# A change to a kernel

A Trainium2 kernel in raw Bass. Each change is traced through the code before it is run; then its result is given, and at the end why.

## The inputs

From the reference program:

~~~python
kernel_name = 'mk_gnn_preln_d4_gnn_r8_953ea3'
~~~

The reference program's inputs, by name, type and shape:

~~~text
x: float32 [12500, 16]
src: int32 [400000]
dst: int32 [400000]
edge_attr_8: float32 [400000, 8]
node_vec1: float32 [12500, 1]
L0_gnn_W1: float32 [16, 96]
L0_gnn_a_src1: float32 [3, 32]
L0_gnn_a_dst1: float32 [3, 32]
L0_gnn_b1: float32 [96]
L0_gnn_W2: float32 [96, 32]
L0_gnn_a_src2: float32 [1, 32]
L0_gnn_a_dst2: float32 [1, 32]
L0_gnn_b2: float32 [32]
L0_gnn_Wf: float32 [32, 16]
L0_gnn_bf: float32 [16]
L1_gnn_W1: float32 [64, 32]
L1_gnn_b1: float32 [64]
L1_gnn_W2: float32 [16, 64]
L1_gnn_b2: float32 [16]
L2_gnn_W_msg_tp: float32 [16, 8, 16]
L2_gnn_W_msg_lin: float32 [16, 16]
L2_gnn_W_upd_tp: float32 [16, 16, 16]
L2_gnn_W_upd_lin: float32 [16, 16]
L3_gnn_pre_w1: float32 [16, 256]
L3_gnn_pre_b1: float32 [256]
L3_gnn_pre_w2: float32 [256, 256]
L3_gnn_pre_b2: float32 [256]
L3_gnn_conv_w: float32 [256, 256]
L3_gnn_conv_b: float32 [256]
L3_gnn_post_w1: float32 [512, 256]
L3_gnn_post_b1: float32 [256]
L3_gnn_post_w2: float32 [256, 16]
L3_gnn_post_b2: float32 [16]
~~~

## The kernel

This version passes the check below. Parts that the changes do not touch are left out, as marked.

~~~python
from contextlib import ExitStack
import concourse.bass as bass
from concourse import mybir
# ... lines 4 to 9 stand in the diff
ds = bass.ds
P = 128
N = 12500
E = 400000
D = 16
EP = E // P
NT = -(-N // P)
NP = NT * P
CH = 125
NCH = EP // CH
SUB = 25
FULL = N // NT
REST = N - FULL * NT
BIG = 1e30
HID = 256
ACCS = 5
MT2 = 40
# ... lines 27 to 32 stand in the diff
    return ap.to_broadcast(shape)
class Chain:
    def __init__(self, eng, sem, base=0):
        self.eng, self.sem, self.base, self.n = eng, sem, base, 0
    def __call__(self, ins):
        ins.then_inc(self.sem, 1)
        self.n += 1
        self.eng.wait_ge(self.sem, self.base + self.n)
def chunks(eng, count, peel, body, ring=2, tail=0):
    assert (count - peel - tail) % ring == 0
    for k in range(peel):
        body(k, k % ring)
    with eng.Fori(0, (count - peel - tail) // ring) as i:
        for j in range(ring):
            body(i * ring + (peel + j), (peel + j) % ring)
    for k in range(count - tail, count):
        body(k, k % ring)
def held(eng, *values):
    return [v if isinstance(v, int) else eng.snap(v) for v in values]
def first(k, n):
    return isinstance(k, int) and k < n
class Kernel:
# ... lines 55 to 58 left out
    def sb(self, name, shape, dt=F32, ctx=None):
        self.uid += 1
        return (ctx or self.ctx).enter_context(self.nc.sbuf_tensor(f"{name}_{self.uid}", shape, dt))
    def ps(self, name, shape, ctx):
        self.uid += 1
        return ctx.enter_context(self.nc.psum_tensor(f"{name}_{self.uid}", shape, F32))
    def sem(self, name, ctx):
        self.uid += 1
        s = ctx.enter_context(self.nc.semaphore(f"{name}_{self.uid}"))
        if s.num in self.sem_seen:
            self.sem_old.append(s)
        self.sem_seen.add(s.num)
        return s
# ... lines 72 to 80 left out
    def dram(self, name, shape, dt=F32):
        return self.nc.dram_tensor(name, shape, dt, kind="Internal").ap()
    def setup(self):
        nc, t = self.nc, self.t
        sb = self.sb
# ... lines 86 to 92 stand in the diff
        self.end_i = sb("end_i", [P, NT], I32)
        self.start_i = sb("start_i", [P, NT], I32)
# ... lines 95 to 101 left out
        self.tail = sb("last_rows", [P, HID])
        self.counts = sb("counts", [P, NT])
        self.order_w = sb("order_weights", [P, 3])
# ... lines 105 to 110 stand in the diff
        self.acc_pe = self.dram("acc_matmul", (NP, D))
        self.acc = [self.dram(f"acc{i}", (NP + P, D)) for i in range(ACCS)]
        with ExitStack() as c:
# ... lines 114 to 121 left out
            s_in, s_dve, s_pool, s_pe = (self.sem(x, c) for x in ("loaded", "dve_done", "pool_done", "pe_done"))
            s_z, s_x, s_samp, s_prep = (self.sem(x, c) for x in ("zeroed", "x_loaded", "samples_written", "prepared"))
# ... lines 124 to 129 stand in the diff
                def _(sp):
                    sp.dma_start(dsti[:], t["dst"].rearrange("(p c) -> p c", p=P)).then_inc(s_in, 16)
                    sp.dma_start(self.sidx[:], t["src"].rearrange("(p c) -> p c", p=P)).then_inc(s_in, 16)
                    sp.wait_ge(s_dve, 2)
# ... lines 134 to 152 left out
                def _(v):
                    v.memset(self.X[:], 0.0).then_inc(s_dve, 1)
                    v.memset(zer[:], 0.0).then_inc(s_dve, 1)
                    v.wait_ge(s_in, 32)
# ... lines 157 to 163 stand in the diff
                    v.wait_ge(s_pool, 5)
# ... lines 165 to 170 stand in the diff
                    pe.wait_ge(s_dve, 3)
                    pe.matmul(pq[:, 0:P], bcast(dstf[:, 0:1], [P, P]), self.ident[:], start=True, stop=True)
                    pe.matmul(pq[:, P:2 * P], bcast(dstf[:, EP - 1:EP], [P, P]), self.ident[:], start=True, stop=True).then_inc(s_pe, 1)
# ... lines 174 to 177 left out
            part = sb("part", [P, NT + 1], F32, c)
# ... lines 179 to 185 left out
            pos = sb("pos", [P, NT], F32, c)
# ... lines 187 to 192 stand in the diff
            wm, wb = sb("column_masks", [P, 3], F32, c), sb("powers", [P, 4], F32, c)
            wi = sb("power_bits", [P, 2], I32, c)
            with self.block() as block:
# ... lines 196 to 275 left out
                def _(pe):
# ... lines 277 to 294 stand in the diff
                    for s in range(3):
# ... lines 296 to 337 left out
    def linear(self, X, K, W, M, Y, bias=None, add=False):
        nc = self.nc
        C, GT = {16: (7, 14), 32: (2, 14), 48: (2, 2)}.get(K, (1, 7))
        groups, turns = NT // GT, GT // C
        KC, MC = C * K, C * M
# ... lines 343 to 417 left out
    def table(self, T, width, tab, starts=None, col=0, w=0):
# ... lines 419 to 435 left out
    def fixup(self, rows, W, tail, heads=0):
# ... lines 437 to 445 left out
            M = sb("maxima", [P, 1 + P])
            T = sb("scratch", [P, P])
            U = sb("scratch2", [P, P])
            neg = sb("neg", [P, P])
# ... lines 450 to 537 left out
    def node_rows(self, rows, R, Y):
        nc = self.nc
        with ExitStack() as c:
            s_g = self.dsem("node_rows")
            with self.block() as block:
                @block.gpsimd
                def _(g):
                    for i in range(NT):
# ... lines 546 to 570 stand in the diff
            s_st = [sem(f"starts_in{b}") for b in range(2)]
            s_g = [self.dsem(f"gathered{b}") for b in range(2)]
            s_o = [sem(f"rows_out{b}") for b in range(2)]
            s_used, s_v, s_e, s_x, s_done, s_pass = (sem(x) for x in (
# ... lines 575 to 579 left out
            HG, HR, HC = 5, 4, 60
# ... lines 581 to 587 left out
            OL = [sb(f"low_onehot{b}", [P, HG, P], BF16) for b in range(HR)]
            OH = [sb(f"high_onehot{b}", [P, HG, NT], BF16) for b in range(HR)]
# ... lines 590 to 625 stand in the diff
                        w(v.tensor_copy(lowf, low))
                        w(v.tensor_scalar(low, idx, 7, None, ALU.logical_shift_right))
                        w(v.tensor_copy(highf, low))
                    def onehots(ob, a):
                        v.tensor_tensor(OL[ob][:], bcast(io[:].unsqueeze(1), [P, HG, P]),
                                        bcast(LOf[:, a:a + HG].unsqueeze(2), [P, HG, P]), ALU.is_equal)
                        v.tensor_tensor(OH[ob][:], bcast(io[:, 0:NT].unsqueeze(1), [P, HG, NT]),
                                        bcast(HIf[:, a:a + HG].unsqueeze(2), [P, HG, NT]), ALU.is_equal).then_inc(s_oh, 1)
                    if part == 0:
                        each = lambda t: t[:].rearrange("p (k c) -> p k c", c=HG)
                        src_bits(w0, self.sidx[:].rearrange("p (k c) -> p k c", c=CH)[:, :, 2 * HC:CH], each(LO), each(LOf), each(HIf))
                        for q in range(EARLY):
# ... lines 638 to 654 stand in the diff
                        w(v.tensor_copy(ST[0][:, 0, :], D0[:, ad_col:ad_col + heads]) if first(k, 1) else
                          v.tensor_copy(M[:, :, 0:1], last_m[:].unsqueeze(2)))
                        for h in range(heads):
# ... lines 658 to 664 stand in the diff
                        if first(k, 1):
                            v.tensor_copy(M[:, :, 0:1], last_m[:].unsqueeze(2))
                        for h in range(heads):
                            ins = v.tensor_tensor_scan(M[:, h, 1:1 + CH], ng, EE[:, h, :], last_m[:, h:h + 1], ALU.add, ALU.max)
                        w(ins)
                        w(v.tensor_tensor(XD[:], M[:, :, 0:CH], bcast(ng.unsqueeze(1), [P, heads, CH]), ALU.add))
# ... lines 671 to 720 stand in the diff
                    @block.vector
# ... lines 722 to 728 stand in the diff
                    @block.vector
                    def _(v):
                        v.tensor_tensor(self.counts[:], self.counts[:], hp[:, 0:NT], ALU.add).then_inc(s1, 1)
                        v.wait_ge(s2, 1)
                        v.tensor_copy(cT[0:NT, :], hp[0:NT, P:2 * P]).then_inc(s1, 1)
# ... lines 734 to 738 left out
                    def _(sp):
                        sp.wait_ge(s1, 2)
                        sp.dma_start(hd.rearrange("(a b) -> a b", b=P), cT[0:NT, :]).then_inc(s3, 16)
                        sp.wait_ge(s3, 16)
# ... lines 743 to 748 stand in the diff
# ... lines 749 to 753 left out
            x = sb("exps", [P, 2, NT, heads])
# ... lines 755 to 800 left out
    def layer0(self):
        nc, t = self.nc, self.t
        F2 = 32
        with ExitStack() as c:
# ... lines 805 to 844 left out
            S1 = sb("S1", [P, NT, 3 * D])
            with ExitStack() as c2:
# ... lines 847 to 850 left out
                with self.block() as block:
                    @block.vector
                    def _(v):
                        v.tensor_copy(T1[:, :, 0:3], Y[:, :, 0:3])
# ... lines 855 to 861 stand in the diff
            S2 = S1[:].rearrange("p t f -> p (t f)")[:, 0:NT * F2].rearrange("p (t f) -> p t f", f=F2)
            with ExitStack() as c2:
                T2 = self.sb("T2", [P, NT, F2 + 2], F32, c2)
                with ExitStack() as c3:
                    Y1 = self.sb("Y1", [P, NT, 96], F32, c3)
                    self.linear(S1, 3 * D, W1b[:], 96, Y1, bias=b1[:])
# ... lines 868 to 874 stand in the diff
                @block.vector
                def _(v):
                    v.tensor_tensor(S2, S2, bcast(b2[:].unsqueeze(1), [P, NT, F2]), ALU.add).then_inc(s_b, 1)
# ... lines 878 to 885 left out
        sb, sem = (lambda n, s, d=F32: self.sb(n, s, d, c)), (lambda n: self.sem(n, c))
# ... lines 887 to 893 left out
        o.s_eq, o.s_sum, o.s_sv, o.s_ixs, o.s_chunk, o.s_pass, o.s_sp = (sem(x) for x in (
            "equality_ready", "sums_ready", "sums_copied", "sum_rows_ready", "chunk_added", "pool_passed", "rows_passed"))
# ... lines 896 to 901 left out
        at, used = held(sp, k * CH + j * o.width * ACCS, k * o.sums + self.row_groups(o, j - 2))
# ... lines 903 to 905 left out
        src = self.src_rows.rearrange("(o c) p -> o c p", o=1)[:, ds(at, n * ACCS), :]
# ... lines 907 to 916 left out
        j, at = g // o.width, g % o.width * ACCS
# ... lines 918 to 924 left out
    def tile_buffers(self, c, o, mt, onehot, lanes=2):
        sb, sem = (lambda n, s, d=F32: self.sb(n, s, d, c)), (lambda n: self.sem(n, c))
        o.mt, o.OW, o.ring, o.lanes = mt, onehot, len(onehot), lanes
        o.LOI = sb("src_bits", [P, mt], I32)
        o.LO = [sb(f"src_row{b}", [P, mt]) for b in range(2)]
        o.H8 = sb("src_lane", [P, mt])
# ... lines 931 to 941 left out
    def src_bits(self, v, w, o, src, b):
        w(v.tensor_copy(o.LOI[:], src))
        w(v.tensor_scalar(o.LOI[:], o.LOI[:], 7, None, ALU.bitwise_and))
        w(v.tensor_copy(o.H8[:], o.LOI[:]))
        w(v.tensor_copy(o.LOI[:], src))
        w(v.tensor_scalar(o.LOI[:], o.LOI[:], 3, None, ALU.logical_shift_right))
        w(v.tensor_copy(o.LO[b][:], o.LOI[:]))
    def lanes(self, v, w, o):
        w(v.tensor_tensor(o.E8[:], bcast(self.iota_f[:, 0:8].unsqueeze(1), [P, o.mt, 8]),
                          bcast(o.H8[:].unsqueeze(2), [P, o.mt, 8]), ALU.is_equal))
# ... lines 952 to 981 left out
        for part in range(PARTS):
# ... lines 983 to 1038 left out
    def sum_accumulators(self, A, parts, clear, rows=None, Y=None):
# ... lines 1040 to 1154 left out
    def sheaf_edges(self, rows, W1z, W2b, b1, b2):
# ... lines 1156 to 1159 left out
        with ExitStack() as c:
# ... lines 1161 to 1169 left out
            Q = sb("products", [P, CH, 2 * D])
# ... lines 1171 to 1213 left out
            with self.block() as block:
                @block.sync
                def _(sp):
                    def load(k, b):
                        at, before, last = held(sp, k * CH, k - 1, k * 1)
                        if not first(k, 2):
                            sp.wait_ge(s_used, before)
                        sp.dma_start(IX[b][:], srcv[:, ds(at, CH)]).then_inc(s_ix[b], 16)
                        if not first(k, 1):
                            sp.wait_ge(s_stu, last)
                        sp.dma_start(ST[:], stv[:, ds(at, CH), :]).then_inc(s_st, 16)
                    def step(k, b):
                        for j in range(o.loads):
                            if j == 2 and not (isinstance(k, int) and k == NCH - 1):
                                load(k + 1, 1 - b)
                            self.rows_in(sp, o, k, b, j)
# ... lines 1230 to 1352 left out
                def _(v):
# ... lines 1354 to 1361 left out
                    def compute(k, b):
# ... lines 1363 to 1373 left out
                        for f in range(D):
                            ins = v.tensor_tensor_scan(XY[:, 0:CH, D + f], sm, ST[:, :, 1 + f], DL[1 - b][:, f:f + 1], ALU.mult, ALU.add)
# ... lines 1376 to 1382 stand in the diff
                        self.src_bits(v, w, o, srcc[:, SC:CH], b)
                        w(v.tensor_scalar(o.LN[b][:], o.LO[b][:], -1.0, None, ALU.mult))
                        v.sem_inc(o.s_lo, 1)
# ... lines 1386 to 1459 left out
    def layer2(self):
# ... lines 1461 to 1463 left out
        with ExitStack() as c:
# ... lines 1465 to 1491 left out
            with ExitStack() as c2:
                A = self.sb("src_sums", [P, NT, D], F32, c2)
                B = self.sb("messages", [P, NT, D], F32, c2)
                OP = self.sb("outer", [P, NT, P], F32, c2)
                U = self.sb("update", [P, NT, D], F32, c2)
# ... lines 1497 to 1521 left out
    def message_edges(self, Wm, NE_):
        nc = self.nc
        W = D + 1
        norm = (D * NE_) ** -0.5
        with ExitStack() as c:
# ... lines 1527 to 1532 stand in the diff
            D0 = sb("first_dst_rows", [P, W])
# ... lines 1534 to 1547 left out
            s_in = [sem(f"inputs_in{b}") for b in range(2)]
            s_used, s_v, s_pm, s_t, s_pt, s_m, s_ms = (sem(x) for x in (
                "inputs_used", "dve_chain", "outer_ready", "transposed", "transposed_copied", "message_ready", "message_copied"))
            s_d0 = self.dsem("first_dst_in")
            GR, GS = -(-CH // 4), o.sums
# ... lines 1553 to 1558 stand in the diff
                def _(sp):
                    def load(k, b, used):
                        at, before = held(sp, k * CH, used)
                        if not first(k, 2):
                            sp.wait_ge(s_used, before)
# ... lines 1564 to 1569 stand in the diff
                                load(k + 1, 1 - b, k * 1)
                            self.rows_in(sp, o, k, b, j)
# ... lines 1572 to 1607 left out
                    def products(k, b):
                        for s in range(GR + 1):
                            if s < GR:
                                transposes(k, b, s)
                            if s >= 1:
                                second(k, b, s - 1)
                            for g in range(GS):
                                if need[g] + 2 == s:
                                    sums(k, g)
                            if s >= 1 and not first(k, 1):
                                for i in tiles[s - 1]:
                                    self.tile_sum(pe, o, k - 1, 1 - b, i)
# ... lines 1620 to 1640 left out
                    def step(k, b):
                        for s in range(GR + 1):
                            if s < GR:
                                n = min(4, CH - 4 * s)
                                r = (b + s) % 2
                                a.wait_ge(s_t, k * GR + (s + 1))
                                if not first(k, 1) or s >= 2:
                                    a.wait_ge(s_m, k * GR + (s - 1))
                                nc.scalar.activation(PT[r][:, 0:n * P], tp[r][:, 0:n * P], ACT.Copy).then_inc(s_pt, 1)
                            if s >= 1:
                                silu(k, s - 1)
                            for g in range(GS):
                                if need[g] + 2 == s:
                                    sums_out(k, b, g)
                            if s < GR and not first(k, 1):
                                if s == 0:
                                    a.wait_ge(o.s_lo, k * 1)
                                for i in tiles[s]:
                                    self.onehot_act(a, o, k - 1, 1 - b, i)
# ... lines 1660 to 1664 left out
                def _(v):
                    w0 = Chain(v, s_v)
# ... lines 1667 to 1669 left out
# ... lines 1670 to 1683 stand in the diff
                        for f in range(D):
                            ins = v.tensor_tensor_scan(XF[b][:, :, f], sm, ST[b][:, :, 1 + f], XF[1 - b][:, CH - 1, f:f + 1], ALU.mult, ALU.add)
# ... lines 1686 to 1781 left out
            s_sp = sem("sp_passed")
# ... lines 1783 to 1883 left out
        RING = 4
        count = EP // SUB
# ... lines 1886 to 1902 left out
                    def load(k, b):
                        at, stored, done = held(sp, k * SUB, turn(k, b, 32) - 32, k - (RING - 2))
                        if not first(k, RING):
                            sp.wait_ge(s_o[b], stored)
                            sp.sem_inc(s_sp, 1)
                            sp.wait_ge(s_done, done)
                            sp.sem_inc(s_sp, 1)
                        sp.dma_start(IX[b][:], srcv[:, ds(at, SUB)]).then_inc(s_ix[b], 16)
# ... lines 1911 to 1966 left out
            s_sp = sem("sp_passed")
# ... lines 1968 to 1974 left out
                    def load(g, i):
                        at, used = held(sp, g * 1, g - 1)
                        if not first(g, 2):
                            sp.wait_ge(s_1, used)
                            sp.sem_inc(s_sp, 1)
                        sp.dma_start(HD[i][:].rearrange("p m n -> p (m n)").unsqueeze(1), hidv[:, ds(at, 1), :]).then_inc(s_hd[i], 16)
# ... lines 1981 to 2087 left out
~~~

## The check

Each version is built for the chip and then run in the instruction-level simulator with its race detector on. The run must end, and the outputs must be finite and agree with the reference within bounds. A version can fail by a data race, a semaphore race, a deadlock, NaN or inf, wrong values, a read of memory that it has not written, or a refusal by the build. The simulator fills memory that was never written with NaN and refuses most reads of bytes that still belong to an earlier tile.

## Change 1, to the kernel above

~~~diff
--- before.py
+++ after.py
@@ -4,6 +4,7 @@
 F32 = mybir.dt.float32
 I32 = mybir.dt.int32
 BF16 = mybir.dt.bfloat16
+F16 = mybir.dt.float16
 ALU = mybir.AluOpType
 ACT = mybir.ActivationFunctionType
 AX = mybir.AxisListType
@@ -27,6 +28,8 @@
 MT = 55
 PARTS = 3
 Q8 = NP // 8
+CODES = -(-Q8 // P)
+BLK = 4
 EQC = CH - MT2
 assert EP * P == E and NCH * CH == EP and EQC % ACCS == 0 and MT >= MT2 and (CH - MT) % ACCS == 0
 def bcast(ap, shape):
@@ -86,7 +89,6 @@
         self.ident = sb("ident", [P, P])
         self.lower = sb("lower", [P, P])
         self.same = sb("same", [P, EP])
-        self.srcf = sb("srcf", [P, EP])
         self.sidx = sb("sidx", [P, EP], I32)
         self.X = sb("X", [P, NT, D])
         self.H = sb("H", [P, NT, D])
@@ -105,6 +107,7 @@
         self.order_t = sb("order_tests", [P, 3])
         self.iota_f = sb("iota_f", [P, P])
         self.src_rows = self.dram("src_rows", (EP, P))
+        self.code_rows = self.dram("src_code_rows", (EP, 2 * P), F16)
         self.starts3 = self.dram("starts3", (E + NP, 3))
         self.starts1 = self.dram("starts1", (E + NP, 1))
         self.starts17 = self.dram("starts17", (E + NP, D + 1))
@@ -124,6 +127,8 @@
             pq = self.ps("bc", [P, 512], c)
             NB = EP // SUB
             samp = sb("samp", [P, NB], F32, c)
+            bits = sb("src_bits", [P, EP], I32, c)
+            srcf, codef, lanef = (sb(n, [P, EP], F32, c) for n in ("srcf", "src_code", "src_lane"))
             samples = self.dram("samples", (P, NB))
             with self.block() as block:
                 @block.sync
@@ -157,7 +162,7 @@
                     v.tensor_copy(dstf[:], dsti[:]).then_inc(s_dve, 1)
                     v.wait_ge(s_dve, 3)
                     v.tensor_copy(samp[:], dstf[:, 0:EP:SUB]).then_inc(s_dve, 1)
-                    v.tensor_copy(self.srcf[:], self.sidx[:])
+                    v.tensor_copy(srcf[:], self.sidx[:])
                     v.tensor_copy(self.dst0_i[:], dsti[:, 0:1])
                     v.memset(self.same[:, 0:1], 0.0)
                     v.tensor_tensor(self.same[:, 1:EP], dstf[:, 1:EP], dstf[:, 0:EP - 1], ALU.is_equal)
@@ -165,6 +170,13 @@
                     v.tensor_copy(self.iota_f[:], ifi[:])
                     v.tensor_copy(io[:], ioi[:])
                     v.tensor_copy(pf[:], pi[:]).then_inc(s_dve, 1)
+                    v.tensor_scalar(bits[:], self.sidx[:], 3, None, ALU.logical_shift_right).then_inc(s_dve, 1)
+                    v.wait_ge(s_dve, 6)
+                    v.tensor_copy(codef[:], bits[:]).then_inc(s_dve, 1)
+                    v.wait_ge(s_dve, 7)
+                    v.tensor_scalar(bits[:], self.sidx[:], 7, None, ALU.bitwise_and).then_inc(s_dve, 1)
+                    v.wait_ge(s_dve, 8)
+                    v.tensor_copy(lanef[:], bits[:]).then_inc(s_dve, 1)
                 @block.tensor
                 def _(pe):
                     pe.wait_ge(s_pool, 7)
@@ -187,6 +199,7 @@
             s_v, s_i, s_g2u = (self.sem(x, c) for x in ("dve_chain", "indices", "samples_used"))
             s_g2, s_g3 = self.dsem("samples_in"), self.dsem("edges_in")
             turned = [sb(f"src_turned{i}", [P, P], F32, c) for i in range(2)]
+            turned16 = [sb(f"src_code_turned{i}", [P, 2, P], F16, c) for i in range(2)]
             tps = [self.ps(f"src_turned_ps{i}", [P, 512], c) for i in range(2)]
             s_tp, s_tc = self.sem("src_turned", c), self.sem("src_turned_copied", c)
             s_to = [self.sem(f"src_rows_out{i}", c) for i in range(2)]
@@ -277,18 +290,24 @@
                     for k in range(NCH):
                         if k >= 2:
                             pe.wait_ge(s_tc, k - 1)
-                        pe.transpose(tps[k % 2][0:CH, 0:P], self.srcf[:, k * CH:(k + 1) * CH], self.ident[:]).then_inc(s_tp, 1)
+                        for i, values in enumerate((srcf, codef, lanef)):
+                            last = pe.transpose(tps[k % 2][0:CH, i * P:(i + 1) * P], values[:, k * CH:(k + 1) * CH], self.ident[:])
+                        last.then_inc(s_tp, 1)
                 @block.scalar
                 def _(a):
                     for k in range(NCH):
                         a.wait_ge(s_tp, k + 1)
                         if k >= 2:
-                            a.wait_ge(s_to[k % 2], 16 * (k // 2))
-                        nc.scalar.activation(turned[k % 2][0:CH, :], tps[k % 2][0:CH, 0:P], ACT.Copy).then_inc(s_tc, 1)
+                            a.wait_ge(s_to[k % 2], 32 * (k // 2))
+                        nc.scalar.activation(turned[k % 2][0:CH, :], tps[k % 2][0:CH, 0:P], ACT.Copy)
+                        nc.scalar.activation(turned16[k % 2][0:CH, :, :], tps[k % 2][0:CH, P:3 * P].rearrange("p (a b) -> p a b", b=P),
+                                             ACT.Copy).then_inc(s_tc, 1)
                         a.wait_ge(s_tc, k + 1)
                         a.dma_start(self.src_rows[k * CH:(k + 1) * CH, :], turned[k % 2][0:CH, :]).then_inc(s_to[k % 2], 16)
+                        a.dma_start(self.code_rows[k * CH:(k + 1) * CH, :],
+                                    turned16[k % 2][0:CH, :, :].rearrange("p a b -> p (a b)")).then_inc(s_to[k % 2], 16)
                     for i in range(2):
-                        a.wait_ge(s_to[i], 16 * ((NCH + 1 - i) // 2))
+                        a.wait_ge(s_to[i], 32 * ((NCH + 1 - i) // 2))
                 @block.gpsimd
                 def _(g):
                     g.wait_ge(s_i, 1)
@@ -546,25 +565,41 @@
                         g.indirect_dma_start(Y[:, i, :], None, rows, bass.IndirectOffsetOnAxis(
                             ap=self.end_i[:, i:i + 1], axis=0)).then_inc(s_g, 16)
                     g.wait_ge(s_g, 16 * NT)
-    def gat_edges(self, tab, WT, heads, F, starts, rows, ad_col, part):
+    def gat_edges(self, tab, WT, heads, F, starts, rows, ad_col, part, spare, load_alpha):
         nc = self.nc
         W = heads * (F + 1)
         R = W + heads
+        HF = heads + F
+        PX = (36, 20)[part]
+        PC = CH - PX
+        NB = PX // BLK
+        HALVES = 8 * F // P
+        LPH = 8 // HALVES
+        RING = (3, 2)[part]
+        FH = 16
+        units = heads * F // FH
+        assert NB * BLK == PX and (2 * NB) % RING == 0
         with ExitStack() as c:
             sb, sem = (lambda n, s, d=F32: self.sb(n, s, d, c)), (lambda n: self.sem(n, c))
-            by_head = lambda t, n: t[:, 0:heads * n].rearrange("p (h c) -> p h c", h=heads)
-            neg = sb("neg", [P, EP])
+            by_head = lambda t, n: t.rearrange("p (h c) -> p h c", h=heads)
+            neg = [sb(f"neg{b}", [P, CH]) for b in range(2)]
             IX = [sb(f"src_index{b}", [P, CH], I32) for b in range(2)]
             G = [sb(f"gathered{b}", [P, CH, WT]) for b in range(2)]
             ST = [sb(f"start_values{b}", [P, CH, heads]) for b in range(2)]
-            AD = by_head(self.ps("alpha_dst", [P, 512], c), CH)
+            if heads > 1:
+                banks = [self.ps(n, [P, 512], c) for n in ("alpha_dst", "maxima", "weights")]
+                at = [0, 0, 0]
+            else:
+                banks = [self.ps("alpha_dst_maxima_weights", [P, 512], c)] * 3
+                at = [0, CH, 2 * CH + 1]
+            AD = by_head(banks[0][:, at[0]:at[0] + heads * CH], CH)
             EE = sb("scores", [P, heads, CH])
-            M = by_head(self.ps("maxima", [P, 512], c), 1 + CH)
-            XP = by_head(self.ps("weights", [P, 512], c), CH)
+            M = by_head(banks[1][:, at[1]:at[1] + heads * (1 + CH)], 1 + CH)
+            XP = by_head(banks[2][:, at[2]:at[2] + heads * CH], CH)
             XD = sb("decays", [P, heads, CH])
             last_ad = sb("last_alpha_dst", [P, heads])
             last_m = sb("last_maxima", [P, heads])
-            PR = sb("products", [P, F, CH])
+            PR = sb("products", [P, FH, CH])
             OUT = [sb(f"scanned{b}", [P, CH, R]) for b in range(2)]
             D0 = sb("first_dst_rows", [P, WT])
             s_ix = [sem(f"index_in{b}") for b in range(2)]
@@ -590,36 +625,96 @@
             hp = self.ps("histogram", [P, 512], c)
             s_io, s_oh, s_ohu = (sem(x) for x in ("iota", "onehots_ready", "onehots_used"))
             assert NT * P >= N and NT <= P and GROUPS % HR == 0 and 2 * HC + HG == CH
+            TB = sb("table_parts", [P, PARTS, CODES, 8 * F], BF16)
+            spare_at = CODES * BLK * P // 2
+            CO = [spare[:, 0:spare_at].bitcast(BF16).rearrange("p (t e) -> p t e", e=BLK * P),
+                  sb("code_onehot1", [P, CODES, BLK * P], BF16)[:]]
+            MK = [spare[:, spare_at + i * BLK * P:spare_at + (i + 1) * BLK * P] for i in range(2)]
+            MK += [sb(f"masked{i}", [P, BLK * P])[:] for i in range(2, 2 * HALVES)]
+            TF = OUT[0][:].rearrange("p c r -> p (c r)")[:, 0:CODES * 8 * F].rearrange("p (t x) -> p t x", t=CODES)
+            CR = [sb(f"code_rows{i}", [P, BLK, 2, P], F16) for i in range(RING)]
+            cid, cidi = sb("code_of", [P, CODES]), sb("code_of_int", [P, CODES], I32)
+            hid, hidi = sb("lane_of", [P, HALVES]), sb("lane_of_int", [P, 1], I32)
+            WS = sb("select_weights", [F, HF])
+            SEL = sb("select", [P, HF])
+            REP = spare[0:F, spare_at + 2 * BLK * P:spare_at + 2 * BLK * P + P]
+            gp = [self.ps(f"lanes_ps{i}", [P, 512], c) for i in range(2 * HALVES)]
+            gq = self.ps("picked_ps", [P, 512], c)
+            (s_tz, s_tf, s_tb, s_al, s_se, s_sel, s_og, s_gp, s_mk, s_gq, s_gc, s_sp) = (sem(x) for x in (
+                "table_cleared", "table_in", "table_split", "alpha_in", "select_weights_ready", "select_ready",
+                "codes_ready", "lanes_ready", "masked_ready", "picked_ready", "picked_copied", "sp_passed"))
+            s_cr = [sem(f"code_rows_in{i}") for i in range(RING)]
+            crow = self.code_rows.rearrange("(o c) x -> o c x", o=1)
             with self.block() as block:
                 @block.sync
                 def _(sp):
+                    sp.wait_ge(s_tz, 1)
+                    feat = tab[:, heads:HF]
+                    for t_ in range(CODES):
+                        m = min(P, Q8 - t_ * P)
+                        sp.dma_start(TF[0:m, t_, :].rearrange("p (h f) -> p h f", f=F),
+                                     feat[t_ * 8 * P:(t_ * P + m) * 8, :].rearrange("(p h) f -> p h f", h=8)).then_inc(s_tf, 16)
+                    load_alpha(sp, WS, s_al)
                     def load(k, b):
                         at, used = held(sp, k * CH, k - 1)
                         if not first(k, 2):
                             sp.wait_ge(s_used, used)
+                            sp.sem_inc(s_sp, 1)
                         sp.dma_start(IX[b][:], srcv[:, ds(at, CH)]).then_inc(s_ix[b], 16)
                         sp.dma_start(ST[b][:], stv[:, ds(at, CH), :]).then_inc(s_st[b], 16)
-                    chunks(sp, NCH, 3, load)
+                    def codes(k, b, q):
+                        i = ((1 - b) * NB + q) % RING
+                        at, picked = held(sp, k * CH + PC + q * BLK, (k - 1) * NB + (q - RING + 1))
+                        if not first(k, 2) or q >= RING:
+                            sp.wait_ge(s_mk, picked)
+                            sp.sem_inc(s_sp, 1)
+                        sp.dma_start(CR[i][:].rearrange("p c a e -> p c (a e)"),
+                                     bcast(crow[:, ds(at, BLK), :], [P, BLK, 2 * P])).then_inc(s_cr[i], 16)
+                    def step(k, b):
+                        if not (isinstance(k, int) and k == NCH - 1):
+                            load(k + 1, 1 - b)
+                            for q in range(NB):
+                                codes(k + 1, 1 - b, q)
+                    load(0, 0)
+                    chunks(sp, NCH, 2, step, tail=1)
                 @block.gpsimd
                 def _(g):
                     g.iota(ioi[:], pattern=[[1, P]], base=0, channel_multiplier=0).then_inc(s_io, 1)
+                    g.iota(cidi[:], pattern=[[P, CODES]], base=0, channel_multiplier=1).then_inc(s_io, 1)
+                    g.iota(hidi[:], pattern=[[0, 1]], base=0, channel_multiplier=1).then_inc(s_io, 1)
                     g.indirect_dma_start(D0[:], None, tab, bass.IndirectOffsetOnAxis(ap=self.dst0_i[:], axis=0)).then_inc(s_d0, 16)
                     def gather(k, b):
                         g.wait_ge(s_ix[b], (k - b) * 8 + 16)
                         g.sem_inc(s_pass, 1)
-                        for j in range(CH):
+                        for j in range(CH if first(k, 1) else PC):
                             g.indirect_dma_start(G[b][:, j, :], None, tab, bass.IndirectOffsetOnAxis(
                                 ap=IX[b][:, j:j + 1], axis=0)).then_inc(s_g[b], 16)
                     chunks(g, NCH, 3, gather)
                 @block.vector
                 def _(v):
                     w0 = Chain(v, s_v)
-                    v.tensor_scalar(neg[:], self.same[:], 1.0, BIG, ALU.subtract, ALU.mult)
+                    v.memset(TF[:, CODES - 1, :], 0.0).then_inc(s_tz, 1)
                     v.memset(last_ad[:], 0.0)
                     v.memset(last_m[:], -BIG)
                     w0(v.memset(OUT[1][:], 0.0))
-                    v.wait_ge(s_io, 1)
+                    v.wait_ge(s_io, 3)
                     w0(v.tensor_copy(io[:], ioi[:]))
+                    w0(v.tensor_copy(cid[:], cidi[:]))
+                    w0(v.tensor_scalar(hidi[:], hidi[:], F.bit_length() - 1, None, ALU.logical_shift_right))
+                    w0(v.tensor_copy(hid[:, 0:1], hidi[:]))
+                    if HALVES > 1:
+                        w0(v.tensor_scalar(hid[:, 1:2], hid[:, 0:1], float(LPH), None, ALU.add))
+                    v.tensor_copy(REP.rearrange("p (a f) -> p a f", f=F), bcast(self.ident[0:F, 0:F].unsqueeze(1), [F, P // F, F]))
+                    v.wait_ge(s_al, 16)
+                    v.tensor_copy(WS[:, heads:HF], self.ident[0:F, 0:F]).then_inc(s_se, 1)
+                    v.wait_ge(s_sel, 1)
+                    w0(v.tensor_copy(SEL[:], gq[:, 0:HF]))
+                    v.wait_ge(s_tf, 16 * CODES)
+                    for i in range(PARTS):
+                        w0(v.tensor_copy(TB[:, i], TF))
+                        if i < PARTS - 1:
+                            w0(v.tensor_tensor(TF, TF, TB[:, i], ALU.subtract))
+                    v.sem_inc(s_tb, 1)
                     K = [0]
                     def src_bits(w, idx, low, lowf, highf):
                         w(v.tensor_scalar(low, idx, P - 1, None, ALU.bitwise_and))
@@ -638,17 +733,37 @@
                             if q >= HR:
                                 v.wait_ge(s_ohu, q - HR + 1)
                             onehots(q % HR, q * HG)
-                    def count_src(k, w):
-                        src_bits(w, self.sidx[:, ds(k * CH + part * HC, HC)], LO[:, 0:HC], LOf[:, 0:HC], HIf[:, 0:HC])
-                        for q in range(GROUPS):
+                    def lanes(k, b, s):
+                        if isinstance(k, int) and k == NCH - 1:
+                            return
+                        if s >= 2:
+                            n, q = b * NB + s - 2, s - 2
+                            v.wait_ge(s_gp, k * NB + (q + 1))
+                            lane = CR[n % RING][:, :, 1, :]
+                            for h in range(HALVES):
+                                ins = v.scalar_tensor_tensor(MK[(n % 2) * HALVES + h].rearrange("p (c e) -> p c e", e=P), lane, hid[:, h:h + 1],
+                                                             gp[(n % 2) * HALVES + h][:].rearrange("p (c e) -> p c e", e=P), ALU.is_equal, ALU.mult)
+                            ins.then_inc(s_mk, 1)
+                        if s < NB:
+                            n = b * NB + s
+                            v.wait_ge(s_cr[n % RING], self.ring_loads(k, b, s, NB, RING))
+                            if s < 2 and not first(k, 1):
+                                v.wait_ge(s_gp, k * NB + (s - 1))
+                            code = CR[n % RING][:, :, 0, :]
+                            for t_ in range(CODES):
+                                ins = v.tensor_scalar(CO[n % 2][:, t_, :].rearrange("p (c e) -> p c e", e=P), code, cid[:, t_:t_ + 1], None, ALU.is_equal)
+                            ins.then_inc(s_og, 1)
+                    def count_src(k, q0, q1):
+                        for q in range(q0, q1):
                             if not first(k, 1) or q >= HR or EARLY:
                                 v.wait_ge(s_ohu, k * GROUPS + (EARLY + q - HR + 1))
                             onehots((EARLY + q) % HR, q * HG)
                     def compute(k, b):
                         w = Chain(v, s_v, w0.n + k * K[0] if not first(k, 1) else w0.n)
-                        sm, ng = self.same[:, ds(k * CH, CH)], neg[:, ds(k * CH, CH)]
+                        sm, ng = self.same[:, ds(k * CH, CH)], neg[b][:]
                         m = k * 8 + 16 - 8 * b if not isinstance(k, int) else 16 * (k // 2 + 1)
-                        count_src(k, w)
+                        w(v.tensor_scalar(ng, sm, 1.0, BIG, ALU.subtract, ALU.mult))
+                        src_bits(w, self.sidx[:, ds(k * CH + part * HC, HC)], LO[:, 0:HC], LOf[:, 0:HC], HIf[:, 0:HC])
                         v.wait_ge(s_st[b], m)
                         if first(k, 1):
                             v.wait_ge(s_d0, 16)
@@ -658,7 +773,11 @@
                             ins = v.tensor_tensor_scan(AD[:, h, :], sm, ST[b][:, :, h], last_ad[:, h:h + 1], ALU.mult, ALU.add)
                         w(ins)
                         w(v.tensor_copy(last_ad[:].unsqueeze(2), AD[:, :, CH - 1:CH]))
-                        v.wait_ge(s_g[b], m * CH)
+                        lanes(k, b, 0)
+                        lanes(k, b, 1)
+                        v.wait_ge(s_g[b], m * PC + (16 * PX if b == 0 else 0))
+                        if not first(k, 1):
+                            v.wait_ge(s_gc, k * NB)
                         w(v.tensor_tensor(EE[:], AD, G[b][:, :, 0:heads].rearrange("p c h -> p h c"), ALU.add))
                         w(v.tensor_scalar(XP, EE[:], 0.2, None, ALU.mult))
                         w(v.tensor_tensor(EE[:], EE[:], XP, ALU.max))
@@ -671,50 +790,110 @@
                         v.tensor_tensor(XD[:], XD[:], M[:, :, 1:1 + CH], ALU.subtract)
                         v.tensor_tensor(XP, EE[:], M[:, :, 1:1 + CH], ALU.subtract).then_inc(s_e, 1)
                         v.tensor_copy(last_m[:].unsqueeze(2), M[:, :, CH:CH + 1])
+                        lanes(k, b, 2)
                         if not first(k, 2):
                             v.wait_ge(s_o[b], m - 16)
                         w(v.tensor_copy(OUT[b][:, :, W:R], M[:, :, 1:1 + CH].rearrange("p h c -> p c h")))
                         v.wait_ge(s_x, k + 1)
-                        for h in range(heads):
-                            w(v.tensor_tensor(PR[:], G[b][:, :, heads:heads + F].rearrange("p c f -> p f c"),
-                                              bcast(XP[:, h, :].unsqueeze(1), [P, F, CH]), ALU.mult))
-                            for f in range(F + 1):
+                        for u in range(units):
+                            h, f0 = u * FH // F, u * FH % F
+                            w(v.tensor_tensor(PR[:], G[b][:, :, heads + f0:heads + f0 + FH].rearrange("p c f -> p f c"),
+                                              bcast(XP[:, h, :].unsqueeze(1), [P, FH, CH]), ALU.mult))
+                            for f in range(0 if f0 == 0 else f0 + 1, f0 + FH + 1):
                                 col = h * (F + 1) + f
-                                ins = v.tensor_tensor_scan(OUT[b][:, :, col], XD[:, h, :], XP[:, h, :] if f == 0 else PR[:, f - 1, :],
+                                ins = v.tensor_tensor_scan(OUT[b][:, :, col], XD[:, h, :], XP[:, h, :] if f == 0 else PR[:, f - 1 - f0, :],
                                                            OUT[1 - b][:, CH - 1, col:col + 1], ALU.mult, ALU.add)
-                            if h < heads - 1:
+                                if f == f0 + FH // 2:
+                                    lanes(k, b, 3 + 2 * u)
+                            if u < units - 1:
                                 w(ins)
+                                lanes(k, b, 4 + 2 * u)
                         ins.then_inc(s_done, 1)
                         v.sem_inc(s_used, 1)
                         v.wait_ge(s_done, k + 1)
+                        seen = 2 + 2 * units
+                        lanes(k, b, seen)
+                        left = NB + 1 - seen
+                        for i in range(left + 1):
+                            count_src(k, GROUPS * i // (left + 1), GROUPS * (i + 1) // (left + 1))
+                            if i < left:
+                                lanes(k, b, seen + 1 + i)
                         if first(k, 1):
                             K[0] = w.n
                         assert w.n == K[0]
-                    chunks(v, NCH, 3, compute)
+                    chunks(v, NCH, 2, compute, tail=1)
                     v.tensor_copy(self.tail[:, 0:R], OUT[(NCH - 1) % 2][:, CH - 1, :])
                 @block.scalar
                 def _(a):
+                    def copies(k, b, q0, q1):
+                        for q in range(q0, q1):
+                            a.wait_ge(s_gq, k * NB + (q + 1))
+                            if q == 0 and not first(k, 1):
+                                a.wait_ge(s_used, k * 1)
+                            nc.scalar.activation(G[1 - b][:, PC + q * BLK:PC + (q + 1) * BLK, 0:HF],
+                                                 gq[:, 0:BLK * HF].rearrange("p (c f) -> p c f", f=HF), ACT.Copy).then_inc(s_gc, 1)
                     def exps(k, b):
                         at = k * CH if isinstance(k, int) else a.snap(k * CH)
+                        more = not (isinstance(k, int) and k == NCH - 1)
                         a.wait_ge(s_e, k + 1)
                         nc.scalar.activation(XD[:], XD[:], ACT.Exp)
                         nc.scalar.activation(XP, XP, ACT.Exp).then_inc(s_x, 1)
+                        early = min(2 * units - 1, NB)
+                        if more:
+                            copies(k, b, 0, early)
                         a.wait_ge(s_done, k + 1)
                         a.dma_start(outv[:, ds(at, CH), :], OUT[b][:]).then_inc(s_o[b], 16)
-                    chunks(a, NCH, 3, exps)
+                        if more:
+                            copies(k, b, early, NB)
+                    chunks(a, NCH, 2, exps, tail=1)
                     for b in range(2):
                         a.wait_ge(s_o[b], 16 * ((NCH + 1 - b) // 2))
                 @block.tensor
                 def _(pe):
+                    pe.wait_ge(s_se, 1)
+                    pe.matmul(gq[:, 0:HF], REP, WS[:], start=True, stop=True).then_inc(s_sel, 1)
                     def count(n, ob, opening):
                         pe.wait_ge(s_oh, n + 1)
                         for j in range(HG):
                             last = pe.matmul(hp[:, 0:NT], OL[ob][:, j, :], OH[ob][:, j, :],
                                              start=opening and j == 0, stop=False, skip_group_check=True)
                         last.then_inc(s_ohu, 1)
+                    def pick(k, b, s):
+                        if isinstance(k, int) and k == NCH - 1:
+                            return
+                        if s >= 2:
+                            n, q = b * NB + s - 2, s - 2
+                            pe.wait_ge(s_mk, k * NB + (q + 1))
+                            if not first(k, 1) or q >= 1:
+                                pe.wait_ge(s_gc, k * NB + q)
+                            for j in range(BLK):
+                                for h in range(HALVES):
+                                    last = pe.matmul(gq[:, j * HF:(j + 1) * HF], MK[(n % 2) * HALVES + h][:, j * P:(j + 1) * P], SEL[:],
+                                                     start=h == 0, stop=h == HALVES - 1)
+                            last.then_inc(s_gq, 1)
+                        if s < NB:
+                            n = b * NB + s
+                            pe.wait_ge(s_og, k * NB + (s + 1))
+                            for h in range(HALVES):
+                                for t_ in range(CODES):
+                                    for i in range(PARTS):
+                                        last = pe.matmul(gp[(n % 2) * HALVES + h][:], TB[:, i, t_, h * P:(h + 1) * P], CO[n % 2][:, t_, :],
+                                                         start=t_ == 0 and i == 0, stop=t_ == CODES - 1 and i == PARTS - 1)
+                            last.then_inc(s_gp, 1)
                     for q in range(EARLY):
                         count(q, q % HR, q == 0)
-                    chunks(pe, NCH * GROUPS, HR, lambda n, ob: count(n + EARLY, (ob + EARLY) % HR, EARLY == 0 and first(n, 1)), HR)
+                    pe.wait_ge(s_tb, 1)
+                    def products(k, b):
+                        seen = 2 + 2 * units
+                        for s in range(seen + 1):
+                            pick(k, b, s)
+                        left = NB + 1 - seen
+                        for i in range(left + 1):
+                            for q in range(GROUPS * i // (left + 1), GROUPS * (i + 1) // (left + 1)):
+                                count(k * GROUPS + (q + EARLY), (EARLY + q) % HR, EARLY == 0 and first(k, 1) and q == 0)
+                            if i < left:
+                                pick(k, b, seen + 1 + i)
+                    chunks(pe, NCH, 2, products, tail=1)
             if part == 0:
                 s1 = sem("counts_kept")
                 with self.block() as block:
@@ -722,7 +901,7 @@
                     def _(v):
                         v.tensor_copy(self.counts[:], hp[:, 0:NT]).then_inc(s1, 1)
             else:
-                cT = sb("counts_T", [P, P])
+                cT = PR[:].rearrange("p f c -> p (f c)")[:, 0:P]
                 hd = self.dram("src_degree", (NP,))
                 s1, s2, s3, s4 = (sem(x) for x in ("counts_ready", "counts_turned", "counts_out", "counts_in"))
                 with self.block() as block:
@@ -743,6 +922,11 @@
                         sp.dma_start(self.deg_s[:], hd.rearrange("(p t) -> p t", p=P)).then_inc(s4, 16)
                         sp.wait_ge(s4, 16)
         self.fixup(rows, W, self.tail, heads)
+    def ring_loads(self, k, b, q, per, ring):
+        if isinstance(k, int):
+            return 16 * ((k * per + q) // ring + 1)
+        turns = 8 * (2 * per // ring)
+        return k * turns + (16 * ((b * per + q) // ring + 1) - b * turns)
     def gat_nodes(self, TN, heads, F, ad_col, rows, S):
         nc = self.nc
         W = heads * (F + 1)
@@ -855,7 +1039,9 @@
                         v.tensor_copy(T1[:, :, 3:3 + D], self.H[:])
                         v.tensor_copy(T1[:, :, 3 + D:6 + D], Y[:, :, 3:6]).then_inc(s_c, 1)
                 self.table(T1, 6 + D, tab1, self.starts3, 3 + D, 3)
-                self.gat_edges(tab1, 6 + D, 3, D, self.starts3, rows1, 3 + D, 0)
+                def load_alpha1(sp, WS, s_al):
+                    sp.dma_start(WS[:, 0:3], W1x[:, 0:3]).then_inc(s_al, 16)
+                self.gat_edges(tab1, 6 + D, 3, D, self.starts3, rows1, 3 + D, 0, S1[:].rearrange("p t f -> p (t f)"), load_alpha1)
                 self.gat_nodes(T1, 3, D, 3 + D, rows1, S1)
             rows2 = self.dram("gat2_rows", (E + 1, F2 + 2))
             tab2 = self.dram("gat2_table", (NP, F2 + 2))
@@ -868,7 +1054,10 @@
                     self.selu(Y1[:], 96)
                     self.linear(Y1, 96, W2x[:], F2 + 2, T2)
                 self.table(T2, F2 + 2, tab2, self.starts1, F2 + 1, 1)
-                self.gat_edges(tab2, F2 + 2, 1, F2, self.starts1, rows2, F2 + 1, 1)
+                def load_alpha2(sp, WS, s_al):
+                    with nc.allow_non_contiguous_dma(reason="a small vector, a value per partition"):
+                        sp.dma_start(WS[:, 0:1], t["L0_gnn_a_src2"].rearrange("h c -> c h")).then_inc(s_al, 16)
+                self.gat_edges(tab2, F2 + 2, 1, F2, self.starts1, rows2, F2 + 1, 1, S1[:].rearrange("p t f -> p (t f)"), load_alpha2)
                 self.gat_nodes(T2, 1, F2, F2 + 1, rows2, S2)
             s_b = self.sem("biased", c)
             with self.block() as block:
@@ -1376,7 +1565,7 @@
                         w(ins)
                         v.tensor_copy(DL[b][:], XY[:, CH - 1, D:2 * D]).then_inc(s_stu, 1)
                         v.wait_ge(s_g[b], m * CH)
-                        v.tensor_copy(srcc[:], self.srcf[:, ds(k * CH, CH)])
+                        v.tensor_copy(srcc[:], IX[b][:])
                         v.tensor_copy(XY[:, 0:CH, 0:D], G[b][:, :, 1:W]).then_inc(s_xy, 1)
                         w(v.tensor_copy(SN[:], G[b][:, :, 0]))
                         v.sem_inc(s_used, 1)
@@ -1527,6 +1716,7 @@
             sb, sem = (lambda n, s, d=F32: self.sb(n, s, d, c)), (lambda n: self.sem(n, c))
             ST = [sb(f"start_values{b}", [P, CH, W]) for b in range(2)]
             EA = [sb(f"edge_attr{b}", [P, CH, NE_]) for b in range(2)]
+            IX = [sb(f"src_index{b}", [P, CH], I32) for b in range(2)]
             XF = [sb(f"dst_features{b}", [P, CH, D]) for b in range(2)]
             PM = [sb(f"outer{b}", [P, 4, D, NE_]) for b in range(2)]
             PT = [sb(f"outerT{b}", [P, 512]) for b in range(2)]
@@ -1553,6 +1743,7 @@
             need = [(ACCS * g + ACCS - 1) // 4 for g in range(GS)]
             tiles = [range(q * MT2 // GR, (q + 1) * MT2 // GR) for q in range(GR)]
             stv = self.starts17[0:E, :].rearrange("(p c) w -> p c w", p=P)
+            srcv = self.t["src"].rearrange("(p c) -> p c", p=P)
             eav = self.t["edge_attr_8"].rearrange("(p c) w -> p c w", p=P)
             with self.block() as block:
                 @block.sync
@@ -1564,6 +1755,7 @@
                             sp.sem_inc(o.s_sp, 1)
                         sp.dma_start(ST[b][:], stv[:, ds(at, CH), :]).then_inc(s_in[b], 16)
                         sp.dma_start(EA[b][:], eav[:, ds(at, CH), :]).then_inc(s_in[b], 16)
+                        sp.dma_start(IX[b][:], srcv[:, ds(at, CH)]).then_inc(s_in[b], 16)
                     def step(k, b):
                         for j in range(o.loads):
                             if j == 2 and not (isinstance(k, int) and k == NCH - 1):
@@ -1670,14 +1862,14 @@
                     def compute(k, b):
                         w = Chain(v, s_v, w0.n + k * K[0] if not first(k, 1) else w0.n)
                         sm = self.same[:, ds(k * CH, CH)]
-                        m = k * 16 + 32 - 16 * b if not isinstance(k, int) else 32 * (k // 2 + 1)
+                        m = k * 24 + 48 - 24 * b if not isinstance(k, int) else 48 * (k // 2 + 1)
                         v.wait_ge(s_in[b], m)
                         if first(k, 1):
                             v.wait_ge(s_d0, 16)
                             w(v.tensor_copy(ST[b][:, 0, :], D0[:]))
-                            v.tensor_copy(srcc[:], self.srcf[:, ds(k * CH, CH)])
+                            v.tensor_copy(srcc[:], IX[b][:])
                         else:
-                            w(v.tensor_copy(srcc[:], self.srcf[:, ds(k * CH, CH)]))
+                            w(v.tensor_copy(srcc[:], IX[b][:]))
                         if not first(k, 2):
                             v.wait_ge(o.s_chunk, k - 1)
                         v.tensor_copy(o.IXS[b][:], self.sidx[:, ds(k * CH, CH)]).then_inc(o.s_ixs, 1)
~~~

### Trace

1. Hunks in order.
- F16, CODES = ceil(1568/128) = 13, BLK = 4.
- `self.srcf` goes; `code_rows` (DRAM, F16) arrives; setup gains `bits`, `srcf`, `codef`, `lanef`, with s_dve reaching 9.
- Setup's second block makes three transposes per chunk into `tps`, two ACT copies and two DMAs; s_to counts 32.
- gat_edges: `neg` is per chunk; AD, M and XP share one bank when heads is 1; new TB, CO, MK, CR, gp, gq, SEL and twelve semaphores, plus s_cr; SP, Pool, DVE, ACT and PE loops change.
- `cT` becomes a view of PR; `ring_loads` is new; layer0 passes S1 as `spare`.
- Sheaf and message edges take `srcc` from `IX[b]`; s_in counts 48.

2. Setup. DVE increments: X 1, zer 2, dstf 3, samp 4, pf 5, then bits 6, codef 7, bits 8, lanef 9. The waits at 6, 7 and 8 match. The second block's PE reads lanef after the first block has ended. Codes reach 12499 >> 3 = 1562, exact in fp16. Three 128-column transposes fill 384 of 512 columns. Chunk k = 2 waits s_to[0] >= 32, both DMAs of k = 0; the final waits are 32*13 and 32*12. The first ACT copy carries no increment, but ACT is strict FIFO and the later copy's increment precedes both DMAs.

3. Does the table load cover what is read? TF is 13*8*F: 1664 elements of OUT[0]'s 6750 in part 0, and 3328 of 4250 in part 1. The last load has m = 32 rows; `v.memset(TF[:, CODES - 1, :], 0.0).then_inc(s_tz, 1)` zeroes the rest and SP waits for it. DVE waits s_tf at 208, the full total. `spare` has 4704 words: CO[0] takes 3328, MK to 4352, REP to 4480, with no overlap.

4. Chunk counts. `chunks(…, NCH, 2, …, tail=1)` gives k = 0, 1, eleven loop trips, then 24 with b = 0; 22 % 2 = 0. Gathers: k = 0 makes 125, later chunks PC. For b = 0 the wait is m*PC + 16*PX: at k = 0, 16*125; at k = 2, 16*(125 + PC). For b = 1 it is m*PC. These agree.

5. CR ring, part 0 (NB = 9, RING = 3). codes(k+1, 1-b, q) uses slot (b*9 + q) % 3, and lanes uses n = b*9 + s, the same slot. At k+1 = 1, q = 3 the wait is s_mk >= 1, the previous reader. At chunk 2 (k+1 = 3), q = 0 needs s_mk >= 16; index 18 reuses index 15, so 16 is right. `ring_loads` at k = 2, b = 0, s = 0: 2*48 + 16 = 112 = 16*(18//3 + 1). Part 1 has NB = 5, RING = 2, turns = 40: k = 3, b = 1, s = 0 gives 120 + 16*3 - 40 = 128 = 16*(15//2 + 1). Both close.

6. Do DVE, PE and ACT agree on s? Part 0 on DVE: 0, 1, 2, then 3..7 inside units, 8, then 9 and 10 between counts; PE runs 0..8 and then the same interleave. Part 1: 0..6, with `left` 0. ACT copies 5 (part 0) or 3 (part 1) blocks before s_done. Lanes 7 of part 0 needs gp of block 5, made in pick 5, which needs s_gc k*9+3; copies 0..2 need picks 2..4, already fed. The last lanes before s_done in part 1 is 5, needing gp of block 3 from pick 3, which waits s_gc k*5+1. No cycle appears.

7. Buffer reuse. gp[n%2] is rewritten at pick(s) after s_mk >= k*NB + s - 1, its reader at s - 2. MK is rewritten after gp of the same q, which PE issued after the matmuls reading q - 2, and PE completes matmuls in program order. CO is guarded by `v.wait_ge(s_gp, k * NB + (s - 1))`. gq waits s_gc; its first use follows the SEL copy through s_mk. ACT's writes into `G[1 - b]` wait s_used >= k, and Pool's gathers touch only j < PC there. DVE waits `s_gc, k * NB` before reading.

8. Operand rules. `scalar_tensor_tensor` has one PSUM input, gp, and F16 lanes from SBUF. Each `tensor_tensor` on EE, XP and M names one PSUM input. DVE and ACT writes into PSUM are fp32. REP is [F, 128] and WS [F, HF], so SEL repeats the weights every F partitions, as `hid` (p >> 4 or p >> 5) requires. Three bf16 parts restore fp32 values closely. Banks: part 0 has 3+1+2+1 = 7; part 1 has 1+1+4+1 = 7.

9. The merged bank. For heads == 1, `banks = [self.ps("alpha_dst_maxima_weights", [P, 512], c)] * 3`, with AD at columns 0..124, M at 125..250 and XP at 251..375: disjoint columns, one 2 KiB bank, all 128 partitions. Which engines touch it? DVE touches all three. ACT runs `nc.scalar.activation(XP, XP, ACT.Exp).then_inc(s_x, 1)`, reading and writing that bank.

10. Are those accesses ordered? DVE issues `v.tensor_tensor(XP, EE[:], M…).then_inc(s_e, 1)`, which releases ACT. DVE then continues without s_x: `v.tensor_copy(last_m[:].unsqueeze(2), M[:, :, CH:CH + 1])` reads M, lanes(k, b, 2) follows, and `w(v.tensor_copy(OUT[b][:, :, W:R], M[:, :, 1:1 + CH]…))` reads M again. Only after that stands `v.wait_ge(s_x, k + 1)`. ACT's only wait is s_e, followed by the Exp of XD and the Exp of XP. Could lanes 2 order them? It waits s_gp from PE, and PE waits on neither s_x nor that Exp. Could the s_o wait? It concerns chunk k - 2. So nothing orders the DVE reads of M against ACT's read and write of XP, in any of the 25 chunks of part 1.

11. Does that matter with disjoint columns? The Trainium skill's PSUM page states that ScalarE and VectorE on one bank and quadrant at the same time raise a collision even at disjoint columns, reads against reads included, and asks for guards by bank. Before the change, M and XP lay in separate `self.ps` tensors of a full bank each, so the same unguarded window was harmless. In part 0 heads is 3 and the banks stay separate. All other uses close: AD is used by DVE only, and DVE's XP reads follow s_x.

12. Remaining places. `cT` over PR serves only after the edge block has ended. Message edges: three DMAs per slot, 48 for k = 0 and 1; at k = 2, b = 0, 2*24 + 48 = 96, correct; `srcc` is read after s_in. The s_used increment there is left out. Sheaf reads `IX[b]` before `v.sem_inc(self…)`-style release, namely the printed `v.sem_inc(s_used, 1)`. The full SBUF total cannot be formed from printed lines.

13. Weighing. Counts, rings and values close in every printed place. The one open access is part 1's shared bank: ACT's Exp of XP against DVE's reads of M, unordered on every schedule. The forecast is a PSUM bank conflict reported as a data race; the remaining doubt is whether the detector judges by bank or only by overlapping bytes.

Verdict before the run: it fails with a data race (chance of passing: 40 in 100).

### Result

The version failed with a data race.

~~~text
PsumBankConflict: PSUM bank conflict (core 0): Activation READ(alpha_dst_maxima_weights_276) and the earlier DVE READ(alpha_dst_maxima_weights_276) both use PSUM bank 0, partitions 0-31, and nothing orders them: the earlier instruction is DVE instruction #5858 and engine Activation is only synchronized with DVE instructions through #5857.
Prior Instruction I-10944 : DVE TensorCopy out=[dt.float32@last_maxima_280_set:[[1, 128], [1, 1]]] in=[dt.float32@alpha_dst_maxima_weights_276_set+250:[[512, 128], [1, 1]]] 
Current Instruction I-12009 : ACT Activation out=[dt.float32@alpha_dst_maxima_weights_276_set+251:[[512, 128], [1, 125]]] in=[dt.float32@alpha_dst_maxima_weights_276_set+251:[[512, 128], [1, 125]], 0, 1, 0] func=ActivationFunctionType.Exp  update:S[exp_done_296]++1
~~~

## Trying a fix

Step 10 found this fault and step 11 its bank rule. DVE #5858 reads M at +250 for `last_m`; ACT reads XP at +251 for Exp, ordered only through #5857, which increments `s_e`. The patch puts both later M reads before that increment, needing no further bank.

~~~diff
--- before.py
+++ after.py
@@ -788,11 +788,11 @@
                         w(ins)
                         w(v.tensor_tensor(XD[:], M[:, :, 0:CH], bcast(ng.unsqueeze(1), [P, heads, CH]), ALU.add))
-                        v.tensor_tensor(XD[:], XD[:], M[:, :, 1:1 + CH], ALU.subtract)
-                        v.tensor_tensor(XP, EE[:], M[:, :, 1:1 + CH], ALU.subtract).then_inc(s_e, 1)
                         v.tensor_copy(last_m[:].unsqueeze(2), M[:, :, CH:CH + 1])
-                        lanes(k, b, 2)
                         if not first(k, 2):
                             v.wait_ge(s_o[b], m - 16)
                         w(v.tensor_copy(OUT[b][:, :, W:R], M[:, :, 1:1 + CH].rearrange("p h c -> p c h")))
+                        v.tensor_tensor(XD[:], XD[:], M[:, :, 1:1 + CH], ALU.subtract)
+                        v.tensor_tensor(XP, EE[:], M[:, :, 1:1 + CH], ALU.subtract).then_inc(s_e, 1)
+                        lanes(k, b, 2)
                         v.wait_ge(s_x, k + 1)
                         for u in range(units):
~~~

Every DVE access to the merged bank now precedes the `s_e` increment or follows the `s_x` wait; `lanes(k, b, 2)` reads only the `gp` banks. The earlier `s_o` wait concerns chunk k - 2, whose store ACT issues before it needs this `s_e`, so no cycle arises. The chain count `w.n` and all space stay unchanged. A second fault in later part 1 code or the message edges could still have been hidden. Chance of passing: 85 in 100.

The patched version passed the check.

The run confirms the order for the merged bank; the patched version was not run on a chip. The patch cures the fault. It gives up the overlap of ACT's Exp with DVE's two M reads and the `s_o` wait, in part 0 too, where M and XP have separate banks. Another place to mend is `banks`: step 8 counts seven in part 1, so XP could likely take an eighth.

## Why change 1 failed

The rule that decides the case is in the Trainium skill's PSUM page: two engines conflict by bank and quadrant, not by bytes, and two reads conflict as well. Before the change these lines were protected by the separate bank-sized `maxima` and `weights` tensors. By the same page a chip is harmed when the two accesses overlap: an error status and wrong reads.

The trace in hindsight. The forecast was right. Steps 9 to 11 decided it, and they hold: they laid out the columns, noted that ACT waits on `s_e` alone, and took the by-bank rule, reads against reads included, from the skill page. One clause of step 11 is too wide: not all of DVE's XP reads follow `s_x`. The read in `w(v.tensor_tensor(EE[:], EE[:], XP, ALU.max))` comes before the `s_e` increment, and is ordered ahead of the Exp by it, so the conclusion stands.

The result settles step 13's doubt "whether the detector judges by bank or only by overlapping bytes": the two reads share no byte, and it objected.

Recounted and holding: 208 table increments, `s_mk` at 16, ring waits of 112 and 128, and 96 for the message edges. Step 12 left the SBUF total and the message edges' `s_used` increment open because those lines are left out. The patched version passed, so neither of them hid a second fault that the check finds.

To carry over. When a change packs PSUM tensors that had their own banks into one, list every engine's access to that bank, reads included, and check that each cross-engine pair that shares a quadrant of 32 partitions is ordered, by a semaphore or a chain of them, even on disjoint columns.
